# A change to a kernel

A Trainium2 kernel in raw Bass. Each change is traced through the code before it is run; then its result is given, and at the end why.

## The inputs

The reference program's inputs, by name, type and shape:

~~~text
x: float32 [2, 512, 1024]
ctx_4096: float32 [2, 1024, 1024]
L0_attn_Wqkv: float32 [1024, 768]
L0_attn_bqkv: float32 [768]
L0_attn_Wo: float32 [256, 1024]
L0_attn_bo: float32 [1024]
L0_xattn_x1_scale: float32 [1]
L0_xattn_x1_zp: float32 [1]
L0_xattn_x2_scale: float32 [1]
L0_xattn_x2_zp: float32 [1]
L0_ffn_c1_w: float32 [16, 1024]
L0_ffn_c2_w: float32 [3584, 16]
L0_ffn_w1: float32 [3584, 1024]
L0_ffn_w2t: float32 [3584, 1024]
~~~

## The kernel

This version passes the check below. Parts that the changes do not touch are left out, as marked.

~~~python
from contextlib import ExitStack
import concourse.bass as bass
from concourse import mybir
P = 128
F32 = mybir.dt.float32
F32R = mybir.dt.float32r
BF16 = mybir.dt.bfloat16
ALU = mybir.AluOpType
ACT = mybir.ActivationFunctionType
AX = mybir.AxisListType
KB = 1024
BANK = 512
U1_BANK = 4
RING = 6
EPS = 1e-5
WARM = 44
FLOOR = -2.0 ** 120
ROUND = 12582912.0
QMAX = 255.0
# ... lines 20 to 28 stand in the diff
    jobs += [("PT", 1, i) for i in range(4)]
    jobs += both("WO", 0) + both("WO", 1) + both("O", 1)
    for t in range(2, 6):
        jobs += both("WO", t)
    jobs += both("CB", 0) + both("WO", 6) + both("XA", 0) + both("WO", 7) + both("XA", 1) + both("CB", 1)
    for t in range(2, 7):
        jobs += both("XA", t)
    jobs += both("T3", 0) + both("T3", 1) + both("XA", 7)
    for t in range(2, 6):
        jobs += both("T3", t)
    jobs += [("U", 0)] + both("T3", 6) + both("T3", 7)
    return jobs
# ... lines 41 to 53 left out
HI_KINDS = ("T1", "Q", "V", "PT", "O", "T3")
def nth(*job):
    return JOBS.index(job)
def last_in(b):
    return max(n for n in range(NJ) if n % RING == b)
def nth_hi(*job):
# ... lines 60 to 66 stand in the diff
    TB = NT // NB
    KD = D // P
    HD = wqkv.shape[3]
    DC = HD // P
    RANK = c1.shape[2]
    SLOTS = P // RANK
    BLK = 64
    NG = c2.shape[0]
    GH = c2.shape[2]
    GJ = GH // P
    SB = TB * P
    SCALE = 1.0 / 16.0
    assert (D, NT, HD, GH, SB, HD ** 0.5) == (1024, 8, 256, BANK // 2, BANK, 1 / SCALE)
    base = (nc.sbuf_base + 31) // 32 * 32
    def at(name, kb, shape, dt):
        t = nc.alloc_sbuf_tensor_at(name, shape, dt, offset=base + int(kb * KB))
        size = 2 if dt == BF16 else 4
        for d in shape[1:]:
            size *= d
        assert base + int(kb * KB) + size <= nc.sbuf_usable_end, name
        return t
# ... lines 88 to 93 stand in the diff
    q_hi, q_lo, k_hi, k_lo, v_hi, v_lo = (
        [at(f"{n}{b}", 144 + 24 * b + 4 * i, [P, TB, HD] if n[0] == "v" else [P, DC, SB], F32R) for b in range(NB)]
        for i, n in enumerate(("q_hi", "q_lo", "k_hi", "k_lo", "v_hi", "v_lo")))
    xn = at("xn", 192, [P, 2, D], F32)
    ctx_raw = at("ctx_raw", 48, [P, 2, D], F32)
    ctx_slot = [ctx_raw[:, 0, :], ctx_raw[:, 1, :], xn[:, 0, :], xn[:, 1, :]]
    probs = at("probs", 56, [P, TB, SB], F32)
    q2 = [at("q2_0", 32, [P, KD, D], BF16), at("q2_1", 96, [P, KD, D], BF16)]
    pT_hi = at("pT_hi", 64, [P, TB, SB], F32R)
    pT_lo = at("pT_lo", 72, [P, TB, SB], F32R)
    oT_hi = [at(f"oT_hi{b}", kb, [P, DC, SB], F32R) for b, kb in enumerate((80, 56))]
    oT_lo = [at(f"oT_lo{b}", kb, [P, DC, SB], F32R) for b, kb in enumerate((84, 60))]
# ... lines 106 to 117 left out
    H = KD // 2
# ... lines 119 to 139 left out
    bo_b = at("bo_b", 200, [P, D], F32)
# ... lines 141 to 149 left out
    id_f = small("id_f", [P, P], F32)
# ... lines 151 to 159 left out
    rstd = small("rstd", [P, NT], F32)
    nmr = small("nmr", [P, NT], F32)
# ... lines 162 to 176 left out
    with ExitStack() as ctx:
# ... lines 178 to 181 left out
        row_sum = {rnd: score_bank[0][:, (4 + rnd) * NT:(5 + rnd) * NT] for rnd in (1, 2)}
        u_bank = [bank[nth("U", 0) % RING], bank[U1_BANK]]
        c1_wide = c1_raw[:, :, :].rearrange("p k (o r) -> p k o r", o=1)
        q1T_bank = bank[7][:, :].bitcast(BF16)
        def sem(name):
# ... lines 187 to 192 stand in the diff
        Wo_loaded = sem("Wo_loaded")
        c1_loaded = sem("c1_loaded")
        c2_loaded = sem("c2_loaded")
        r_loaded = [sem(f"r_loaded{i}") for i in range(4)]
        w2_loaded = [sem(f"w2_loaded{j}") for j in range(2)]
# ... lines 198 to 203 left out
        mm_done = sem("mm_done")
        hi_done = sem("hi_done")
        bank_free = sem("bank_free")
        vec = sem("vec")
        mv_done = sem("mv_done")
        mean_ready = sem("mean_ready")
        var_done = sem("var_done")
        normed3 = sem("normed3")
        eps_ready = sem("eps_ready")
        root_table = sem("root_table")
# ... lines 214 to 219 stand in the diff
        W_lo_done = sem("W_lo_done")
        bo_added = sem("bo_added")
        nbias_ready = sem("nbias_ready")
        exp_done = sem("exp_done")
        Wo_hi_done = sem("Wo_hi_done")
# ... lines 225 to 261 left out
        unit_done = sem("unit_done")
        unit_added = sem("unit_added")
        def job_bank(*job):
            return bank[nth(*job) % RING]
        def job_pair(kind, a):
# ... lines 267 to 272 stand in the diff
            return t if rnd == 1 else TB + t
        def value_halves(b, i):
            first, second = (bank[7], job_bank("V", b, i)) if (b, i) == (0, 0) else 2 * (job_bank("V", b, i),)
            return first[:, 0:HD], second[:, HD:2 * HD]
        NU = 2 * NT
# ... lines 278 to 312 left out
        def _(sp):
            def load_x(*tiles):
                for t in tiles:
                    sp.dma_start(x[:, t, :], x_in[t]).then_inc(x_loaded[t], 16)
            def load_W(i, *halves):
                for h in halves:
                    k = slice(h * KD // 2, (h + 1) * KD // 2)
                    sp.dma_start(W_raw[:, i, k, :], wqkv[i][:, k, :]).then_inc(W_loaded[i][h], 16)
            load_x(0, 1)
            load_W(W_ORDER[0], 0, 1)
            load_x(2, 3)
            load_W(W_ORDER[1], 0, 1)
            for dst, src in ((bqk_s[:, :], bqk), (bv_b[:, :], bv.partition_broadcast(P)),
                             (bo_b[:, :], bo.partition_broadcast(P))):
                sp.dma_start(dst, src).then_inc(bias_loaded, 16)
# ... lines 328 to 336 stand in the diff
                sp.dma_start(ctx_slot[i % 4], ctx_in[i]).then_inc(ctx_loaded[i % 4], 16)
            def load_r(g, i):
                r, a = divmod(i, 2)
                sp.dma_start(raws[i][:, :, :].rearrange("p k m -> p (k m)"),
                             w1[g * GJ + r][:, a * BANK:(a + 1) * BANK]).then_inc(r_loaded[i], 16)
            def load_w2(g, j):
                sp.dma_start(w2_raw[:, j, :], w2[g * GJ + j]).then_inc(w2_loaded[j], 16)
            def load_c2(g):
                for i in range(SLOTS):
                    sp.dma_start(c2_raw[RANK * i:RANK * (i + 1), :], c2[g]).then_inc(c2_loaded, 16)
            sp.wait_ge(mm_done, nth("V", 1, 1) + 1)
            sp.dma_start(c1_raw[:, :, :], c1).then_inc(c1_loaded, 16)
            sp.wait_ge(mm_done, nth("O", 1, 1) + 1)
# ... lines 350 to 353 left out
            sp.wait_ge(mm_done, nth("CB", 1, 1) + 1)
            load_c2(0)
            sp.wait_ge(c2_done, 1)
            load_c2(1)
            def next_group(g, last):
                sp.wait_ge(hid_done, g * 4 + 4)
                for i in (2, 3, 0, 1):
                    load_r(g + 1, i)
                if not last:
                    sp.wait_ge(c2_done, g + 2)
                    load_c2(g + 2)
                sp.wait_ge(unit_done, g * NU + NU)
# ... lines 366 to 370 left out
            for p in range(1, NU - 2, 2):
                t = tile_order(NG - 1)[p // 2]
                sp.wait_ge(unit_added, (NG - 1) * NU + p + 1)
                sp.dma_start(out[t], x[:, t, :]).then_inc(stored, 16)
            t = tile_order(NG - 1)[NT - 1]
            for n in range(2):
                c = slice(n * BANK, (n + 1) * BANK)
                sp.wait_ge(unit_added, (NG - 1) * NU + NU - 1 + n)
                sp.dma_start(out[t][:, c], x[:, t, c]).then_inc(stored, 16)
            sp.wait_ge(stored, 16 * (NT + 1))
        @block.gpsimd
        def _(pool):
            nc.gpsimd.memset(id_f[:, :], 0.0).then_inc(ident_zeroed, 1)
            pool.wait_ge(ident_zeroed, 1)
            nc.gpsimd.affine_select(out=id_f[:, :], in_=id_f[:, :], compare_op=ALU.not_equal, fill=1.0,
                                    base=0, pattern=[[-1, P]], channel_multiplier=1).then_inc(ident_ready, 1)
            for n, i in enumerate(W_ORDER):
                for h in range(2):
                    if (n, h) == (0, 0):
                        pool.wait_ge(V_hi_done, 1)
                    else:
                        pool.wait_ge(W_hi_done, 2 * n + h)
                    k = slice(h * KD // 2, (h + 1) * KD // 2)
# ... lines 394 to 402 stand in the diff
                        pool.wait_ge(bo_added, NT)
                    pool.wait_ge(q2_done, KD * (b + 1))
                else:
                    pool.wait_ge(summing, b * (KD - 2) + i - 1)
                add = q2_sum[b][:, :].bitcast(F32) if i > 1 else q2[b][:, 0, :]
                nc.gpsimd.tensor_tensor(q2_sum[b][:, :], add, q2[b][:, i, :],
                                        ALU.add).then_inc(q2_summed if i == KD - 1 else summing, 1)
            def cut_Wo():
                pool.wait_ge(Wo_hi_done, 1)
                nc.gpsimd.tensor_tensor(Wo_lo[:, :, :], Wo_raw[:, :, :], Wo_hi[:, :, :].bitcast(F32),
                                        ALU.subtract).then_inc(Wo_lo_done, 1)
            for i in range(NB * KD):
                pool.wait_ge(ctx_rounded, i + 1)
                if i == KD:
                    add_q2(0, 1)
                    add_q2(0, 2)
                    pool.wait_ge(mm_done, nth("Q", 1, 3) + 1)
                nc.gpsimd.tensor_scalar(q2[i // KD][:, i % KD, :], ctx_slot[i % 4], -(ROUND + CENTRE), 1.0,
                                        ALU.add, ALU.mult).then_inc(q2_done, 1)
# ... lines 422 to 427 left out
            add_q2(0, 7)
            pool.wait_ge(c1_hi_done, 1)
            odd = c1_cut[:, :, :, :].rearrange("p k (a s) r -> p k a s r", s=2)[:, :, :, 1, :]
            nc.gpsimd.tensor_tensor(odd, c1_wide.to_broadcast([P, KD, SLOTS // 2, RANK]), odd.bitcast(F32),
                                    ALU.subtract).then_inc(c1_done, 1)
# ... lines 433 to 439 stand in the diff
                pool.wait_ge(rstd_ready, nth_chain(2, t) + 1)
                if t >= 4:
                    pool.wait_ge(mm_done, nth("T3", t - 4, 1) + 1)
                nc.gpsimd.tensor_scalar(xn3[t % 4][:, :], x[:, t, :], rstd[:, t:t + 1], nmr[:, t:t + 1], ALU.mult,
                                        ALU.add).then_inc(normed3, 1)
            def lo_A(g, i, raw, hi, lo):
                pool.wait_ge(A_hi_done, cuts_before(g) + (i + 1))
                nc.gpsimd.tensor_tensor(lo[:, :, :], raw[:, :, :], hi[:, :, :].bitcast(F32), ALU.subtract).then_inc(A_lo_done, 1)
            def lo_w2(g, j):
                pool.wait_ge(w2_hi_done, g * GJ + (j + 1))
                nc.gpsimd.tensor_tensor(w2_lo[:, j, :], w2_raw[:, j, :], w2_hi[:, j, :].bitcast(F32), ALU.subtract).then_inc(w2_lo_done, 1)
# ... lines 451 to 473 left out
            def lo_T(n, half):
                pool.wait_ge(T_hi_done, 2 * (1, 2, 4, 3).index(n) + half + 1)
                k = slice(2 * half, 2 * half + 2)
                nc.gpsimd.tensor_tensor(T_lo[n][:, k, :], T_raw[n][:, k, :], T_hi[n][:, k, :].bitcast(F32),
                                        ALU.subtract).then_inc(T_lo_done, 1)
# ... lines 479 to 536 left out
        def _(act):
            def roots(rnd, t):
# ... lines 539 to 542 left out
                else:
                    act.wait_ge(mv_done, s.stop if rnd == 0 else NT + s.stop - TB)
                nc.scalar.activation(sdev[:, s], var[rnd][:, s] if on_act(rnd, t) else mv[:, s, 1], ACT.Sqrt, bias=eps,
                                     scale=4.0).then_inc(sdev_ready, 1)
            def variance(rnd, t):
# ... lines 548 to 551 left out
                nc.scalar.activation(spread[:, n % 2, :], x[:, t, :], ACT.Square, bias=mean32[rnd][:, t:t + 1],
                                     scale=1.0 / 32.0, accum_out=var[rnd][:, t:t + 1]).then_inc(var_done, 1)
            def norm(rnd, t):
                act.wait_ge(rstd_ready, nth_chain(rnd, t) + 1)
                if rnd == 0 and t >= 2:
                    act.wait_ge(mm_done, nth("T1", t - 2, 1) + 1)
                if rnd == 1 and t < 2:
                    act.wait_ge(q2_done, 2 * KD - 1 + t)
                if rnd == 1 and t >= 2:
                    act.wait_ge(q1_done, t - 1)
                dst = xn[:, t % 2, :]
                mul, add = (qmul, qadd) if rnd == 1 else (rstd, nmr)
                func = ACT.Relu if rnd == 1 else ACT.Identity
                nc.scalar.activation(dst, x[:, t, :], func, bias=add[:, t:t + 1],
                                     scale=mul[:, t:t + 1]).then_inc(normed, 1)
            def hi_T(rnd, t, h):
                job = ("T1" if rnd == 0 else "T3", t, h)
                act.wait_ge(mm_done, nth(*job) + 1)
# ... lines 570 to 575 stand in the diff
                nc.scalar.activation(W_hi[:, i, k, :], W_raw[:, i, k, :], ACT.Copy).then_inc(W_hi_done, 1)
            def hi_Q(b, c):
                act.wait_ge(mm_done, nth("Q", b, c) + 1)
                if b == 0 and c == 0:
                    act.wait_ge(bias_loaded, 48)
# ... lines 581 to 583 left out
                nc.scalar.activation(dst[:, c % DC, :], job_bank("Q", b, c)[:, :], ACT.Identity,
                                     bias=bqk_s[:, c:c + 1], scale=1.0).then_inc(hi_done, 1)
            def hi_V(b, i):
                act.wait_ge(vbias_added, 2 * b + i + 1)
                if (b, i) == (0, 0):
                    for s, pv in enumerate(value_halves(0, 0)):
                        last = nc.scalar.activation(v_hi[0][:, s, :], pv, ACT.Copy)
                    last.then_inc(hi_done, 1)
                    return
                nc.scalar.activation(v_hi[b][:, 2 * i:2 * i + 2, :],
                                     job_bank("V", b, i)[:, :].rearrange("p (t d) -> p t d", t=2),
                                     ACT.Copy).then_inc(hi_done, 1)
            def exp(b, i):
                n = b * TB + i
                act.wait_ge(nbias_ready, n + 1)
                if b == 0 and i == 0:
                    act.wait_ge(mm_done, nth("V", 0, 1) + 1)
                if b == 1:
                    act.wait_ge(mm_done, nth("PT", 0, i) + 1)
                nc.scalar.activation(probs[:, i, :], job_bank("S", b, i)[:, :], ACT.Exp, bias=nbias[:, n:n + 1],
                                     scale=SCALE, accum_out=psum_row[:, n:n + 1]).then_inc(exp_done, 1)
            def hi_PT(b, i):
                act.wait_ge(mm_done, nth("PT", b, i) + 1)
                nc.scalar.activation(pT_hi[:, :, i * P:(i + 1) * P],
                                     job_bank("PT", b, i)[:, :].rearrange("p (k m) -> p k m", k=TB),
                                     ACT.Copy).then_inc(hi_done, 1)
            def hi_O(b, c):
                act.wait_ge(mm_done, nth("O", b, c) + 1)
                nc.scalar.activation(oT_hi[b][:, c, :], job_bank("O", b, c)[:, :], ACT.Copy).then_inc(hi_done, 1)
            def scale_ctx(i):
                act.wait_ge(ctx_loaded[i % 4], 16 * (i // 4 + 1))
                nc.scalar.activation(ctx_slot[i % 4], ctx_slot[i % 4], ACT.Relu, bias=qp[:, 3:4],
                                     scale=inv2).then_inc(ctx_scaled, 1)
            def copy_q1T(t):
                act.wait_ge(q1T_done, t + 1)
                if t >= 2:
                    act.wait_ge(mm_done, nth("XA", t - 2, 1) + 1)
                nc.scalar.activation(q1T[:, t % 2, :, :], q1T_bank.rearrange("p (k m) -> p k m", k=KD),
                                     ACT.Copy).then_inc(q1T_copied, 1)
# ... lines 623 to 632 left out
            def hi_A(g, i, src, slot):
                nc.scalar.activation(slot[:, :, :], src[:, :, :], ACT.Copy).then_inc(A_hi_done, 1)
            def plain_hi(g, i):
                if i == 0:
                    if g == 0:
                        act.wait_ge(mm_done, nth("O", 1, 1) + 1)
# ... lines 639 to 642 left out
            def hi_w2(g, j):
                act.wait_ge(w2_loaded[j], g * 16 + 16)
                if isinstance(g, int) and g == 0:
                    act.wait_ge(mm_done, nth("XA", NT - 1, 1) + 1)
                nc.scalar.activation(w2_hi[:, j, :], w2_raw[:, j, :], ACT.Copy).then_inc(w2_hi_done, 1)
            def hi_T_sum(n, half):
                act.wait_ge(T_summing, {1: 3, 2: 8, 4: 12, 3: 17}[n] + {1: 3, 2: 2, 4: 2, 3: 3}[n] * half)
                k = slice(2 * half, 2 * half + 2)
                nc.scalar.activation(T_hi[n][:, k, :], T_raw[n][:, k, :], ACT.Copy).then_inc(T_hi_done, 1)
            def copy_p1(g):
                act.wait_ge(prod_done, fast(g, 4, 0))
                nc.scalar.activation(p1, bank[0][:, :], ACT.Copy).then_inc(p1_copied, 1)
            def hi_u(b):
                if b == 0:
                    act.wait_ge(mm_done, nth("U", 0) + 1)
                else:
                    act.wait_ge(u1_done, 1)
                nc.scalar.activation(u_stack[:, b * SB:(b + 1) * SB], u_bank[b][:, :], ACT.Copy).then_inc(u_hi_done, 1)
# ... lines 661 to 667 left out
            def both(f, *a):
                f(*a, 0)
                f(*a, 1)
# ... lines 671 to 674 left out
            norm(0, 0)
            norm(0, 1)
            both(hi_T, 0, 0)
            hi_W(W_ORDER[0], 1)
            both(hi_T, 0, 1)
            roots(0, 2)
            hi_W(W_ORDER[1], 0)
            norm(0, 2)
            norm(0, 3)
            both(hi_T, 0, 2)
            hi_W(W_ORDER[1], 1)
# ... lines 686 to 705 stand in the diff
            for i in range(4):
                scale_ctx(i)
            for c in range(4):
                hi_Q(1, c)
                scale_ctx(2 * c + 4)
                scale_ctx(2 * c + 5)
            hi_V(1, 0)
# ... lines 713 to 715 left out
            hi_V(1, 1)
            act.wait_ge(mm_done, nth("V", 1, 1) + 1)
            act.dma_start(Wo_raw[:, :, :], wo).then_inc(Wo_loaded, 16)
# ... lines 719 to 722 left out
            nc.scalar.activation(Wo_hi[:, :, :], Wo_raw[:, :, :], ACT.Copy).then_inc(Wo_hi_done, 1)
# ... lines 724 to 732 left out
            nc.scalar.activation(c1_cut[:, :, :, :], c1_wide.to_broadcast([P, KD, SLOTS, RANK]),
                                 ACT.Copy).then_inc(c1_hi_done, 1)
# ... lines 735 to 832 left out
        def _(dve):
            chained = [0]
            def link(ins, off=0):
                chained[0] += 1
                ins.then_inc(vec, 1)
                dve.wait_ge(vec, chained[0] + off)
            def free(ins):
                ins.then_inc(bank_free, 1)
            def stats_of(t, kind=None):
                for n in range(2):
                    if kind:
                        dve.wait_ge(bank_free, nth(kind, t, n) + 1)
                    ins = nc.vector.bn_stats(stats[:, t, 6 * n:6 * n + 6], x[:, t, n * BANK:(n + 1) * BANK])
                link(ins)
                nc.vector.bn_aggr(mv[:, t, :], stats[:, t, :]).then_inc(mv_done, 1)
            def mean_of(rnd, kind, t):
                dve.wait_ge(bank_free, nth(kind, t, 1) + 1)
                nc.vector.tensor_scalar(mean32[rnd][:, t:t + 1], row_sum[rnd][:, t:t + 1], -1.0 / (32 * D), None,
                                        ALU.mult).then_inc(mean_ready, 1)
            def norm_scale(rnd, t):
# ... lines 853 to 862 left out
                if rnd == 1:
                    nc.vector.tensor_scalar(qmul[:, s], rstd_ps[:, s], inv1, None, ALU.mult)
                    link(nc.vector.scalar_tensor_tensor(nmr_ps[:, s], mean, minus, rstd_ps[:, s], ALU.mult, ALU.mult))
                    nc.vector.tensor_scalar(qadd[:, s], nmr_ps[:, s], inv1, qp[:, 1:2], ALU.mult,
                                            ALU.add).then_inc(rstd_ready, 1)
                else:
                    nc.vector.reciprocal(rstd[:, s], root[:, s])
                    nc.vector.scalar_tensor_tensor(nmr[:, s], mean, minus, rstd_ps[:, s], ALU.mult,
                                                   ALU.mult).then_inc(rstd_ready, 1)
            def lo_T(rnd, t, halves=(0, 1)):
                for h in halves:
                    job = ("T1" if rnd == 0 else "T3", t, h)
                    dve.wait_ge(hi_done, nth_hi(*job) + 1)
                    k, m = slice(4 * h, 4 * h + 4), slice((t % TB) * P, (t % TB + 1) * P)
# ... lines 877 to 882 stand in the diff
                free(nc.vector.scalar_tensor_tensor(
                    lo[b][:, c % DC, :], job_bank("Q", b, c)[:, :], bqk_s[:, c:c + 1],
                    hi[b][:, c % DC, :].bitcast(F32), ALU.add, ALU.subtract))
            def lo_V(b, i):
                dve.wait_ge(mm_done, nth("V", b, i) + 1)
                if (b, i) == (0, 0):
                    for pv in value_halves(0, 0):
                        last = nc.vector.tensor_tensor(pv, pv, bv_b[:, :], ALU.add)
                    last.then_inc(vbias_added, 1)
                    dve.wait_ge(hi_done, nth_hi("V", 0, 0) + 1)
                    for s, pv in enumerate(value_halves(0, 0)):
                        last = nc.vector.tensor_tensor(v_lo[0][:, s, :], pv, v_hi[0][:, s, :].bitcast(F32), ALU.subtract)
                    free(last)
                    return
                pv = job_bank("V", b, i)[:, :].rearrange("p (t d) -> p t d", t=2)
                nc.vector.tensor_tensor(
                    pv, pv, bv_b[:, :].rearrange("p (o d) -> p o d", o=1).to_broadcast([P, 2, HD]),
                    ALU.add).then_inc(vbias_added, 1)
                dve.wait_ge(hi_done, nth_hi("V", b, i) + 1)
                free(nc.vector.tensor_tensor(v_lo[b][:, 2 * i:2 * i + 2, :], pv,
                                             v_hi[b][:, 2 * i:2 * i + 2, :].bitcast(F32), ALU.subtract))
            def maxima(b):
                for i in range(TB):
                    n = b * TB + i
                    dve.wait_ge(mm_done, nth("S", b, i) + 1)
                    link(nc.vector.reduce_max(smax[:, n:n + 1], job_bank("S", b, i)[:, :], AX.X))
                    nc.vector.tensor_scalar(nbias[:, n:n + 1], smax[:, n:n + 1], -SCALE, None,
                                            ALU.mult).then_inc(nbias_ready, 1)
# ... lines 911 to 925 left out
            def add_WO(t):
                dve.wait_ge(bo_added, t + 1)
                dve.wait_ge(mm_done, nth("WO", t, 1) + 1)
                if on_act(1, t):
                    nc.vector.scalar_tensor_tensor(x[:, t, :], job_pair("WO", t), pinv[:, t:t + 1], x[:, t, :], ALU.mult,
                                                   ALU.add, accum_out=row_sum[1][:, t:t + 1]).then_inc(bank_free, 2)
                    mean_of(1, "WO", t)
                else:
                    nc.vector.scalar_tensor_tensor(x[:, t, :], job_pair("WO", t), pinv[:, t:t + 1], x[:, t, :], ALU.mult,
                                                   ALU.add).then_inc(bank_free, 2)
            def round_ctx(i):
                r = ctx_slot[i % 4]
                dve.wait_ge(ctx_scaled, i + 1)
# ... lines 939 to 945 stand in the diff
                    dve.wait_ge(mm_done, nth("CB", b, n) + 1)
                    free(nc.vector.tensor_scalar(corr[:, b, n * BANK:(n + 1) * BANK], job_bank("CB", b, n)[:, :],
                                                 cs, None, ALU.mult))
            def row_biases():
                dve.wait_ge(q1_done, NT)
                nc.vector.tensor_scalar(rowbias[:, :], q1_sum[:, :], rb_mul, rb_add, ALU.mult,
                                        ALU.add).then_inc(rowbias_ready, 1)
            def add_XA(t):
                dve.wait_ge(corr_added, t + 1)
                dve.wait_ge(mm_done, nth("XA", t, 1) + 1)
                nc.vector.scalar_tensor_tensor(x[:, t, :], job_pair("XA", t), s12, x[:, t, :], ALU.mult, ALU.add,
                                               accum_out=row_sum[2][:, t:t + 1]).then_inc(bank_free, 2)
                mean_of(2, "XA", t)
            def lo_u(b):
                dve.wait_ge(u_hi_done, b + 1)
                for q in (1, 3):
                    quarter = slice(32 * q, 32 * q + 32)
                    lo = u_stack[quarter, b * SB:(b + 1) * SB]
                    ins = nc.vector.tensor_tensor(lo, u_bank[b][quarter, :], lo.bitcast(F32), ALU.subtract)
# ... lines 965 to 968 left out
            def cut_c2(g, off=0):
# ... lines 970 to 972 left out
                nc.vector.tensor_tensor(c2_stack[half, :], c2_raw[half, :], c2_stack[half, :].bitcast(F32),
                                        ALU.subtract).then_inc(c2_done, 1)
# ... lines 975 to 988 left out
            def lo_h(g, r, b):
                dve.wait_ge(h_hi_done, g * 4 + (c_order(g).index((r, b)) + 1))
                s = slice(b * SB, (b + 1) * SB)
                nc.vector.scalar_tensor_tensor(h_lo[:, r, s], bank[c_bank(g, r, b)][:, :], 0.0,
                                               h_hi[:, r, s].bitcast(F32), ALU.max, ALU.subtract).then_inc(h_lo_done, 1)
            def add_sum(dst, src, part):
                return nc.vector.tensor_tensor(dst, bank[src][:, :], part, ALU.add).then_inc(sum_done, 1)
# ... lines 996 to 1021 left out
            def add_unit(g, p):
# ... lines 1023 to 1025 left out
                if isinstance(g, int) and g == 0:
# ... lines 1027 to 1029 left out
                    nc.vector.scalar_tensor_tensor(x[:, t, c], bank[unit_banks(g)[p]][:, :], rowbias[:, t:t + 1],
                                                   x[:, t, c], ALU.add, ALU.add).then_inc(unit_added, 1)
                else:
                    nc.vector.tensor_tensor(x[:, t, c], bank[unit_banks(g)[p]][:, :], x[:, t, c],
                                            ALU.add).then_inc(unit_added, 1)
# ... lines 1035 to 1047 left out
            lo_T(0, 0, (0,))
            first_stats(3)
            lo_T(0, 0, (1,))
            norm_scale(0, 2)
            lo_T(0, 1)
            lo_T(0, 2)
            dve.wait_ge(bias_loaded, 48)
# ... lines 1055 to 1070 stand in the diff
            nc.vector.tensor_tensor(s12, qp[:, 0:1], qp[:, 2:3], ALU.mult)
            nc.vector.tensor_scalar(d1, qp[:, 1:2], -1.0, CENTRE, ALU.mult, ALU.add)
            link(nc.vector.tensor_scalar(d2, qp[:, 3:4], -1.0, CENTRE, ALU.mult, ALU.add))
            nc.vector.tensor_tensor(cs, s12, d1, ALU.mult)
            link(nc.vector.tensor_tensor(rb_mul, s12, d2, ALU.mult))
            nc.vector.scalar_tensor_tensor(rb_add, rb_mul, float(D), d1, ALU.mult, ALU.mult).then_inc(qp_ready, 1)
# ... lines 1077 to 1079 left out
            nc.vector.tensor_copy(id_b[:, :], id_f[:, :]).then_inc(id_b_ready, 1)
# ... lines 1081 to 1092 left out
            nc.vector.tensor_scalar(ones_r[:, :], id_f[:, :], 0.0, 1.0, ALU.mult, ALU.add).then_inc(ones_r_ready, 1)
# ... lines 1094 to 1210 left out
        def _(pe):
            def take_bank(*job):
                n = nth(*job)
                if n >= RING:
                    pe.wait_ge(bank_free, n - RING + 1)
            def made(*job):
                pe.wait_ge(bank_free, nth(*job) + 1)
            def split_mm(dst, pairs, between=lambda n: None, open_ended=False):
                for n, ((ah, al), (bh, bl)) in enumerate(pairs):
# ... lines 1220 to 1222 left out
                    last = nc.tensor.matmul(dst, al, bh, start=False, stop=n == len(pairs) - 1 and not open_ended)
                return last
            def transpose_norm(rnd, t):
                if rnd == 2:
                    pe.wait_ge(normed3, t + 1)
                else:
                    pe.wait_ge(normed, t + 1)
                for h in range(2):
                    job = ("T1" if rnd == 0 else "T3", t, h)
                    take_bank(*job)
                    for k in range(4):
                        c = slice((4 * h + k) * P, (4 * h + k + 1) * P)
# ... lines 1235 to 1240 stand in the diff
                for s in range(2):
                    if s == 0:
                        pe.wait_ge(V_hi_done, 1)
                    else:
                        take_bank("V", 0, 0)
                    pe.wait_ge(hi_done, nth_hi("T1", s, 1) + 1)
                    for k in range(KD):
                        if s == 0 and k == KD // 2:
                            pe.wait_ge(W_hi_done, 1)
                        nc.tensor.matmul(out[s], xT_hi[0][:, k, cols[s]], W_hi[:, 2, k, :], start=k == 0, stop=False)
                for h in range(2):
                    pe.wait_ge(W_lo_done, h + 1)
                    for s in range(2):
                        for k in range(h * KD // 2, (h + 1) * KD // 2):
                            nc.tensor.matmul(out[s], xT_hi[0][:, k, cols[s]], W_lo[:, 2, k, :], start=False, stop=False)
                for s in range(2):
                    made("T1", s, 1)
                    for k in range(KD):
                        last = nc.tensor.matmul(out[s], xT_lo[0][:, k, cols[s]], W_hi[:, 2, k, :], start=False,
                                                stop=k == KD - 1)
                    if s == 0:
                        between()
                last.then_inc(mm_done, 1)
            def project_qk(b, c):
# ... lines 1265 to 1270 stand in the diff
                          for k in range(KD)]).then_inc(mm_done, 1)
            def project_v(b, i, halfway=lambda: None):
                take_bank("V", b, i)
                def second_half(n):
                    if n == KD // 2:
                        pe.wait_ge(W_lo_done, 2)
                for s in range(2):
# ... lines 1278 to 1283 left out
                    last = split_mm(job_bank("V", b, i)[:, s * HD:(s + 1) * HD],
                                    [((xT_hi[b][:, k, m], xT_lo[b][:, k, m]), (W_hi[:, 2, k, :], W_lo[:, 2, k, :]))
                                     for k in range(KD)], second_half)
                last.then_inc(mm_done, 1)
            def scores(b, i):
# ... lines 1289 to 1292 left out
                split_mm(job_bank("S", b, i)[:, :],
                         [((q_hi[b][:, c, m], q_lo[b][:, c, m]), (k_hi[b][:, c, :], k_lo[b][:, c, :]))
                          for c in range(DC)]).then_inc(mm_done, 1)
            def transpose_probs(b, i):
                take_bank("PT", b, i)
                pe.wait_ge(exp_done, b * TB + i + 1)
                for k in range(TB):
                    last = nc.tensor.transpose(job_bank("PT", b, i)[:, k * P:(k + 1) * P],
                                               probs[:, i, k * P:(k + 1) * P], id_f[:, :])
                last.then_inc(mm_done, 1)
            def mix_values(b, c):
# ... lines 1304 to 1307 left out
                split_mm(job_bank("O", b, c)[:, :],
                         [((v_hi[b][:, k, m], v_lo[b][:, k, m]), (pT_hi[:, k, :], pT_lo[:, k, :]))
                          for k in range(TB)]).then_inc(mm_done, 1)
            def project_out(t):
# ... lines 1312 to 1316 left out
                for n in range(2):
                    take_bank("WO", t, n)
                    c = slice(n * BANK, (n + 1) * BANK)
                    split_mm(job_bank("WO", t, n)[:, :],
                             [((oT_hi[t // TB][:, d, m], oT_lo[t // TB][:, d, m]), (Wo_hi[:, d, c], Wo_lo[:, d, c]))
                              for d in range(DC)]).then_inc(mm_done, 1)
# ... lines 1323 to 1329 left out
            def transpose_q1(t):
# ... lines 1331 to 1333 left out
                for k in range(KD):
                    last = nc.tensor.transpose(q1T_bank[:, k * P:(k + 1) * P], q1[:, t % 4, k * P:(k + 1) * P],
                                               id_b[:, :])
                last.then_inc(q1T_done, 1)
            def quantised_product(t):
# ... lines 1339 to 1343 left out
                for n in range(2):
                    take_bank("XA", t, n)
                    for k in range(KD):
                        last = nc.tensor.matmul(job_bank("XA", t, n)[:, :], q1T[:, t % 2, k, :],
# ... lines 1348 to 1350 left out
            def rank_projection(b, between=lambda n: None):
# ... lines 1352 to 1358 left out
                for k in range(KD):
                    between(k)
                    for part in (xT_hi, xT_lo):
                        last = nc.tensor.matmul(u_bank[b][:, :], c1_cut[:, k].rearrange("p s r -> p (s r)"),
# ... lines 1363 to 1365 left out
            def score_pair(g, n):
# ... lines 1367 to 1378 left out
                for s in range(2):
                    t = 2 * pair_order(g)[n] + s
                    last = nc.tensor.matmul(score_bank[n % 2][:, s * GH:(s + 1) * GH], u_stack[:, t * P:(t + 1) * P],
                                            c2_stack[:, :], start=True, stop=True)
                last.then_inc(score_done, 1)
            def product(dst, hi, lo, B, first, closed=False, between=lambda n: None):
                B_hi, B_lo = B
                for k in range(H):
# ... lines 1387 to 1389 left out
                    last = nc.tensor.matmul(dst, lo[:, k, :], B_hi[:, k, :], start=False, stop=closed and k == H - 1)
                return last
            def hidden_mask(g, r, b, alone=False):
                pe.wait_ge(pick_ready, g * PAIRS + (pair_order(g).index(2 * b + 1) + 1))
                for i in range(TB):
                    last = nc.tensor.matmul(bank[c_bank(g, r, b)][:, i * P:(i + 1) * P],
# ... lines 1396 to 1457 left out
            def outputs(g, last_group=False):
                for p in range(NU):
# ... lines 1460 to 1466 left out
                    for j in range(GJ):
# ... lines 1468 to 1471 left out
                        last = nc.tensor.matmul(dst, h_lo[:, j, m], w2_hi[:, j, c], start=False, stop=j == GJ - 1)
                    last.then_inc(unit_done, 1)
                    if not last_group and p in (1, 4, 9, 13):
                        score_pair(g + 1, (1, 4, 9, 13).index(p))
            pe.wait_ge(ident_ready, 1)
            for i in range(WARM):
                nc.tensor.transpose(bank[7][:, (i % 4) * P:(i % 4 + 1) * P], id_f[:, :], id_f[:, :])
            transpose_norm(0, 0)
# ... lines 1480 to 1497 stand in the diff
            project_v(1, 1)
            for i in range(TB):
                transpose_probs(0, i)
            for i in range(TB):
# ... lines 1502 to 1562 left out
def kernel(x, ctx_4096, L0_attn_Wqkv, L0_attn_bqkv, L0_attn_Wo, L0_attn_bo, L0_xattn_x1_scale, L0_xattn_x1_zp,
# ... lines 1564 to 1568 left out
    wqkv, bqkv = np.asarray(L0_attn_Wqkv), np.asarray(L0_attn_bqkv)
    B, S, D = x.shape
    HD = D // 4
    nt, kd, ni = B * S // P, D // P, L0_ffn_w1.shape[0] // P
    c1, c2, w1, w2 = (np.asarray(a) for a in (L0_ffn_c1_w, L0_ffn_c2_w, L0_ffn_w1, L0_ffn_w2t))
# ... lines 1574 to 1579 stand in the diff
        "bv": bqkv[2 * HD:],
        "wo": np.asarray(L0_attn_Wo).reshape(HD // P, P, D).transpose(1, 0, 2),
        "bo": np.asarray(L0_attn_bo),
        "s1": np.asarray(L0_xattn_x1_scale), "z1": np.asarray(L0_xattn_x1_zp),
        "s2": np.asarray(L0_xattn_x2_scale), "z2": np.asarray(L0_xattn_x2_zp),
        "c1": c1.T.reshape(kd, P, rank).transpose(1, 0, 2),
        "c2": c2.reshape(-1, BANK // 2, rank).transpose(0, 2, 1),
        "w1": w1.reshape(ni, P, kd, P).transpose(0, 3, 2, 1).reshape(ni, P, D),
        "w2": w2.reshape(ni, P, D),
# ... lines 1589 to 1596 left out
~~~

## The check

Each version is built for the chip and then run in the instruction-level simulator with its race detector on. The run must end, and the outputs must be finite and agree with the reference within bounds. A version can fail by a data race, a semaphore race, a deadlock, NaN or inf, wrong values, a read of memory that it has not written, or a refusal by the build. The simulator fills memory that was never written with NaN and refuses most reads of bytes that still belong to an earlier tile. The race detector takes semaphore waits and drains, with what follows from them, as order. Queue order serves between TensorE's matmuls and transposes, except in the row-tile case below; on another engine it does not order a compute instruction's write after an earlier compute instruction's read, whatever the distance. It also counts as data races, when nothing orders them, two engines on one PSUM bank and 32-partition quadrant, reads included; two matmuls from different row tiles of one tiling mode into one bank and quadrant; and two Pool instructions in which different Q7 cores both read or both write the same 16 partitions, the cores being counted from each operand's start partition. A wait on an engine's compute instruction covers its earlier compute instructions. Most reads of SBUF or PSUM bytes last written under another tensor's name are refused, padding included.

## Change 1, to the kernel above

~~~diff
--- before.py
+++ after.py
@@ -20,9 +20,8 @@
 CENTRE = 128.0
 def job_order():
     both = lambda kind, a: [(kind, a, 0), (kind, a, 1)]
-    jobs = both("T1", 0) + both("T1", 1) + both("T1", 2) + [("V", 0, 0)] + both("T1", 3) + [("V", 0, 1)]
-    jobs += [("Q", 0, 0), ("Q", 0, 1)] + both("T1", 4) + [("Q", 0, 2)] + both("T1", 5)
-    jobs += [("Q", 0, 3)] + both("T1", 6) + both("T1", 7)
+    jobs = both("T1", 0) + both("T1", 1) + both("T1", 2) + [("V", 0, 0)] + both("T1", 3)
+    jobs += [("Q", 0, 0), ("R", 0), ("Q", 0, 1), ("R", 1), ("Q", 0, 2), ("Q", 0, 3), ("V", 0, 1)]
     jobs += [("S", 0, i) for i in range(4)]
     jobs += [("Q", 1, c) for c in range(4)] + both("V", 1)
     jobs += [("PT", 0, i) for i in range(4)] + [("S", 1, i) for i in range(4)] + both("O", 0)
@@ -60,7 +59,7 @@
     return sum(j[0] in HI_KINDS for j in JOBS[:nth(*job)])
 def nth_chain(rnd, t):
     return next(n for n, (r, first, count) in enumerate(CHAINS) if r == rnd and first <= t < first + count)
-def decoder_layer(nc, x_in, ctx_in, wqkv, bqk, bv, wo, bo, s1, z1, s2, z2, c1, c2, w1, w2, out):
+def decoder_layer(nc, x_in, xT_in, ctx_in, wqkv, bqk, bv, wo, bo, s1, z1, s2, z2, c1, c2, w1, w2, out):
     D = x_in.shape[2]
     NT = x_in.shape[0]
     NB = 2
@@ -88,6 +87,7 @@
     x = at("x", 0, [P, NT, D], F32)
     xT_hi = [at(f"xT_hi{b}", 32 + 32 * b, [P, KD, SB], F32R) for b in range(NB)]
     xT_lo = [at(f"xT_lo{b}", 48 + 32 * b, [P, KD, SB], F32R) for b in range(NB)]
+    xT_raw = at("xT_raw", 80, [P, KD, SB], F32)
     W_hi = at("W_hi", 96, [P, 3, KD, HD], F32R)
     W_lo = at("W_lo", 120, [P, 3, KD, HD], F32R)
     W_raw = at("W_raw", 168, [P, 3, KD, HD], F32)
@@ -187,6 +187,7 @@
             return ctx.enter_context(nc.semaphore(name))
         x_loaded = [sem(f"x_loaded{t}") for t in range(NT)]
         W_loaded = [[sem(f"W_loaded{i}_{h}") for h in range(2)] for i in range(3)]
+        xT_loaded = sem("xT_loaded")
         bias_loaded = sem("bias_loaded")
         qp_loaded = sem("qp_loaded")
         ctx_loaded = [sem(f"ctx_loaded{i}") for i in range(4)]
@@ -214,6 +215,9 @@
         sdev_ready = sem("sdev_ready")
         rstd_ready = sem("rstd_ready")
         normed = sem("normed")
+        xT_normed = sem("xT_normed")
+        xT_hi_done = sem("xT_hi_done")
+        xT_lo_done = sem("xT_lo_done")
         vbias_added = sem("vbias_added")
         W_hi_done = sem("W_hi_done")
         V_hi_done = sem("V_hi_done")
@@ -267,6 +271,8 @@
             n = nth(kind, a, 0) % RING
             assert n % 2 == 0 and nth(kind, a, 1) == nth(kind, a, 0) + 1
             return banks[:, n * BANK:(n + 2) * BANK]
+        def token_pair(p, h):
+            return (slice(None), slice(4 * h, 4 * h + 4), slice(2 * p * P, 2 * (p + 1) * P))
         def on_act(rnd, t):
             return rnd == 2 or rnd == 1 and t < TB
         def nth_var(rnd, t):
@@ -328,9 +334,10 @@
             load_x(4, 5)
             load_W(W_ORDER[2], 0, 1)
             load_x(6, 7)
+            sp.dma_start(xT_raw[:, :, :], xT_in).then_inc(xT_loaded, 16)
             for i, src in enumerate((s1, z1, s2, z2)):
                 sp.dma_start(qp[:, i:i + 1], src.partition_broadcast(P)).then_inc(qp_loaded, 16)
-            sp.wait_ge(mm_done, nth("T1", 7, 1) + 1)
+            sp.wait_ge(mm_done, nth("V", 0, 1) + 1)
             for i in range(NB * KD):
                 if i >= 4:
                     sp.wait_ge(q2_done, i - 3)
@@ -394,9 +401,24 @@
                     nc.gpsimd.tensor_tensor(W_lo[:, i, k, :], W_raw[:, i, k, :], W_hi[:, i, k, :].bitcast(F32),
                                             ALU.subtract).then_inc(W_lo_done, 1)
             pool.wait_ge(bias_loaded, 48)
-            for t in range(NT):
-                pool.wait_ge(normed, t + 1)
-                nc.gpsimd.tensor_tensor(x[:, t, :], x[:, t, :], bo_b[:, :], ALU.add).then_inc(bo_added, 1)
+            def add_bo(*tiles):
+                for t in tiles:
+                    if t < TB:
+                        pool.wait_ge(normed, t + 1)
+                    else:
+                        pool.wait_ge(mv_done, t + 1)
+                    nc.gpsimd.tensor_tensor(x[:, t, :], x[:, t, :], bo_b[:, :], ALU.add).then_inc(bo_added, 1)
+            def lo_xT(p):
+                for h in range(2):
+                    pool.wait_ge(xT_hi_done, 2 * p + h + 1)
+                    at_pair = token_pair(p, h)
+                    nc.gpsimd.tensor_tensor(xT_lo[1][at_pair], xT_raw[at_pair], xT_hi[1][at_pair].bitcast(F32),
+                                            ALU.subtract).then_inc(xT_lo_done, 1)
+            add_bo(0, 1, 2, 3)
+            lo_xT(0)
+            add_bo(4)
+            lo_xT(1)
+            add_bo(5, 6, 7)
             def add_q2(b, i):
                 if i == 1:
                     if b == 0:
@@ -433,7 +455,7 @@
             for i in range(1, KD):
                 add_q2(1, i)
             def add_corr(t):
-                pool.wait_ge(normed, NT + t + 1)
+                pool.wait_ge(normed, TB + t + 1)
                 pool.wait_ge(bank_free, nth("CB", t // TB, 1) + 1)
                 nc.gpsimd.tensor_tensor(x[:, t, :], x[:, t, :], corr[:, t // TB, :], ALU.add).then_inc(corr_added, 1)
             def norm3(t):
@@ -570,6 +592,14 @@
                 nc.scalar.activation(
                     xT_hi[t // TB][:, 4 * h:4 * h + 4, (t % TB) * P:(t % TB + 1) * P],
                     job_bank(*job)[:, :].rearrange("p (k m) -> p k m", k=4), ACT.Copy).then_inc(hi_done, 1)
+            def hi_xT(p):
+                for h in range(2):
+                    if h == 0:
+                        act.wait_ge(xT_normed, p + 1)
+                    else:
+                        act.wait_ge(bank_free, nth("R", p) + 1)
+                    at_pair = token_pair(p, h)
+                    nc.scalar.activation(xT_hi[1][at_pair], xT_raw[at_pair], ACT.Copy).then_inc(xT_hi_done, 1)
             def hi_W(i, h):
                 act.wait_ge(W_loaded[i][h], 16)
                 k = slice(h * KD // 2, (h + 1) * KD // 2)
@@ -686,20 +716,14 @@
             hi_V(0, 0)
             both(hi_T, 0, 3)
             both(hi_W, W_ORDER[2])
-            hi_V(0, 1)
             roots(0, 4)
-            norm(0, 4)
-            norm(0, 5)
             hi_Q(0, 0)
             hi_Q(0, 1)
-            both(hi_T, 0, 4)
-            norm(0, 6)
+            hi_xT(0)
             hi_Q(0, 2)
-            both(hi_T, 0, 5)
-            norm(0, 7)
+            hi_xT(1)
             hi_Q(0, 3)
-            both(hi_T, 0, 6)
-            both(hi_T, 0, 7)
+            hi_V(0, 1)
             for i in range(TB):
                 exp(0, i)
             act.wait_ge(qp_ready, 1)
@@ -877,6 +901,18 @@
                     free(nc.vector.tensor_tensor(
                         xT_lo[t // TB][:, k, m], job_bank(*job)[:, :].rearrange("p (k m) -> p k m", k=4),
                         xT_hi[t // TB][:, k, m].bitcast(F32), ALU.subtract))
+            def norm_xT(p):
+                dve.wait_ge(mm_done, nth("R", p) + 1)
+                dve.wait_ge(xT_loaded, 16)
+                row = job_bank("R", p)[:, :].rearrange("p (s o m) -> p s o m", s=2, o=1)
+                scale, shift = (row[:, s].to_broadcast([P, 4, 2 * P]) for s in range(2))
+                for h in range(2):
+                    part = xT_raw[token_pair(p, h)]
+                    link(nc.vector.tensor_tensor(part, part, scale, ALU.mult))
+                    last = nc.vector.tensor_tensor(part, part, shift, ALU.add)
+                    if h == 0:
+                        last.then_inc(xT_normed, 1)
+                free(last)
             def lo_Q(b, c):
                 dve.wait_ge(hi_done, nth_hi("Q", b, c) + 1)
                 hi, lo = (q_hi, q_lo) if c < DC else (k_hi, k_lo)
@@ -939,7 +975,7 @@
                 nc.vector.tensor_scalar(r, r, QMAX, ROUND, ALU.min, ALU.add).then_inc(ctx_rounded, 1)
             def round_q1(t):
                 r = xn[:, t % 2, :]
-                dve.wait_ge(normed, NT + t + 1)
+                dve.wait_ge(normed, TB + t + 1)
                 nc.vector.tensor_scalar(r, r, QMAX, ROUND, ALU.min, ALU.add).then_inc(q1_rounded, 1)
             def copy_CB(b):
                 for n in range(2):
@@ -1055,16 +1091,14 @@
             lo_V(0, 0)
             lo_T(0, 3)
             first_stats(4, 5, 6, 7)
-            lo_V(0, 1)
             norm_scale(0, 4)
             lo_Q(0, 0)
+            norm_xT(0)
             lo_Q(0, 1)
-            lo_T(0, 4)
+            norm_xT(1)
             lo_Q(0, 2)
-            lo_T(0, 5)
             lo_Q(0, 3)
-            lo_T(0, 6)
-            lo_T(0, 7)
+            lo_V(0, 1)
             dve.wait_ge(qp_loaded, 64)
             nc.vector.reciprocal(inv1, qp[:, 0:1])
             nc.vector.reciprocal(inv2, qp[:, 2:3])
@@ -1235,6 +1269,15 @@
                         src = xn3[t % 4][:, c] if rnd == 2 else xn[:, t % 2, c]
                         last = nc.tensor.transpose(job_bank(*job)[:, k * P:(k + 1) * P], src, id_f[:, :])
                     last.then_inc(mm_done, 1)
+            def spread_rows(p):
+                pe.wait_ge(rstd_ready, nth_chain(0, TB) + 1)
+                take_bank("R", p)
+                for s, rows in enumerate((rstd, nmr)):
+                    for i in range(2):
+                        t, c = TB + 2 * p + i, (2 * s + i) * P
+                        last = nc.tensor.transpose(job_bank("R", p)[:, c:c + P],
+                                                   rows[:, t:t + 1].to_broadcast([P, P]), id_f[:, :])
+                last.then_inc(mm_done, 1)
             def first_values(between):
                 out = value_halves(0, 0)
                 cols = [slice(s * P, (s + 1) * P) for s in range(2)]
@@ -1265,6 +1308,8 @@
                 take_bank("Q", b, c)
                 if b == 0:
                     pe.wait_ge(W_lo_done, 2 * W_ORDER.index(c // DC) + 2)
+                    if c == 0:
+                        made("T1", TB - 1, 1)
                 m = slice((c % DC) * P, (c % DC + 1) * P)
                 split_mm(job_bank("Q", b, c)[:, :],
                          [((W_hi[:, c // DC, k, m], W_lo[:, c // DC, k, m]), (xT_hi[b][:, k, :], xT_lo[b][:, k, :]))
@@ -1480,18 +1525,16 @@
             transpose_norm(0, 1)
             first_values(lambda: transpose_norm(0, 2))
             transpose_norm(0, 3)
+            project_qk(0, 0)
+            spread_rows(0)
+            project_qk(0, 1)
+            spread_rows(1)
+            project_qk(0, 2)
+            project_qk(0, 3)
             project_v(0, 1)
-            project_qk(0, 0)
-            project_qk(0, 1)
-            transpose_norm(0, 4)
-            project_qk(0, 2)
-            transpose_norm(0, 5)
-            project_qk(0, 3)
-            transpose_norm(0, 6)
-            transpose_norm(0, 7)
             for i in range(TB):
                 scores(0, i)
-            made("T1", NT - 1, 1)
+            pe.wait_ge(xT_lo_done, 4)
             for c in range(4):
                 project_qk(1, c)
             project_v(1, 0)
@@ -1574,6 +1617,7 @@
     rank = c1.shape[0]
     laid = {
         "x_in": x.reshape(nt, P, D),
+        "xT_in": x[1].T.reshape(kd, P, S).transpose(1, 0, 2),
         "ctx_in": ctx.reshape(B * kd, P, D),
         "wqkv": wqkv.reshape(kd, P, 3, HD).transpose(2, 1, 0, 3),
         "bqk": bqkv[:2 * HD].reshape(2 * HD // P, P).T,
~~~

### Trace

1. The hunks in order.
- `job_order`: T1 tiles 4 to 7 go, R 0 and 1 arrive, V(0,1) moves after Q(0,3).
- Signature: adds `xT_in`. Allocation: `xT_raw` at 80 KiB, [P,8,512] F32, 16 KiB.
- Semaphores: `xT_loaded`, `xT_normed`, `xT_hi_done`, `xT_lo_done`. Helper: `token_pair`.
- SP: one load of `xT_raw`; the ctx wait becomes V(0,1).
- Pool: `add_bo` waits on `mv_done` for t>=4; `lo_xT`; `add_corr` index uses TB.
- ACT: `hi_xT`; reordered block; norms 4 to 7 removed.
- DVE: `norm_xT`; `round_q1` index uses TB; reordered block.
- PE: `spread_rows`; a `made` in `project_qk`; reordered calls; wait on `xT_lo_done` 4.
- Host: `xT_in` from `x[1].T`.

2. Job numbers. T1 0..2 are 0 to 5, V(0,0)=6, T1(3)=7,8, Q00=9, R0=10, Q01=11, R1=12, Q02=13, Q03=14, V01=15, S0=16. Before the change S0 was 22. The shift is 6 = RING, so every later job keeps its bank and the parity assert in `job_pair` holds. R0 is in bank 4, R1 in bank 0.

3. Does each counter follow that order?
- `mm_done` on PE: T1 0, T1 1, T1 2 inside `first_values`, V00, T1 3, Q00, R0, Q01, R1, Q02, Q03, V01. One increment per job, in order.
- `hi_done` on ACT: V00, T1 3, Q00, Q01, Q02, Q03, V01. R is not in `HI_KINDS`, and `nth_hi` skips it. It matches.
- `bank_free` on DVE: lo_V00, lo_T(3), lo_Q00, norm_xT(0), lo_Q01, norm_xT(1), lo_Q02, lo_Q03, lo_V01. It matches 9 to 15.
- `vbias_added`: V00 then V01 gives 1, 2, as `2 * b + i + 1` asks.

4. Is bank reuse safe? R0 takes bank 4 at `bank_free >= 5`, after T1(2,0) is freed. R1 takes bank 0 at 7, after V00 is freed. V01 (bank 3) waits 10, after Q00. S0 (bank 4) waits 11, which is `free(last)` of `norm_xT(0)`; only DVE read that bank. No two engines meet on a bank here.

5. `xT_raw` and `xT_lo[1]`: `48 + 32` is 80, so both cover 80 to 96 KiB. Is some byte read under the wrong name? `lo_xT(p)` writes `xT_lo[1][at_pair]` from `xT_raw[at_pair]`, the same elements in one instruction. After pair 0 is turned into `xT_lo`, later reads of `xT_raw` touch only other halves, or columns 256 to 511. DVE's pair 0 accesses and ACT's read come before Pool's write through `xT_hi_done`. PE reads `xT_lo[1]` only after `pe.wait_ge(xT_lo_done, 4)`, when all four parts carry that name. This closes.

6. First write of these bytes: the SP load comes at the start, and the other printed tenants (`oT_hi0` at 80, `oT_lo0` at 84) are written after O(0,...), which PE issues after V(1,1). PE's `xT_lo_done` wait brings DVE, ACT and Pool accesses before it. `xT_hi[1]` at 64 to 80 is followed by `pT_hi` and `pT_lo` after PT0, also behind V(1,1). Allocations in the left-out lines cannot be placed.

7. `norm_xT`: `dve.wait_ge(xT_loaded, 16)` is the full count of a single DMA. The multiply is linked, so the add sees its result. The next half writes k 4..7, disjoint from k 0..3. Operands: part [P,4,256] in SBUF; `row[:, s]` is [P,1,256] broadcast to [P,4,256] in PSUM. That is one PSUM input, which the Trainium skill's PSUM page allows for VectorE.

8. `spread_rows` values. `c = (2*s+i)*P` puts rstd for two tiles in columns 0 to 255 and nmr in 256 to 511, which is how `s=2` splits the row. Transposing a column broadcast along the free dimension gives out[j,m] = rstd[m] on every partition j, the row needed. The fp32 input matches the fp32 bank. Is the zero step on a PE operand legal? The Trainium skill describes later dims as step and count pairs without excluding 0; dim 0 still steps one row. The form rests on that encoding, a small remaining risk.

9. Are rstd and nmr ready and kept? PE waits `rstd_ready` on chain (0,4). The only round 0 `norm_scale` from tile 4 on is `norm_scale(0, 4)`, and old `norm(0, 7)` waited on `nth_chain(0, 7)`, so that chain reaches tile 7. The increment is on the nmr instruction, covering the reciprocal before it. The next writer, round 2 on DVE, follows DVE's own wait for `mm_done` R1, so the PE reads are finished.

10. Host layout: `x[1].T.reshape(kd,P,S).transpose(1,0,2)` gives feature k*128+p in [p,k,token], the layout that the tile transposes made. Tiles 4 to 7 are batch 1 since S=512. The value is x*rstd+nmr, rounded twice instead of once, an fp32-level difference. The call that passes the inputs is left out; in `laid` the key stands second, as in the signature.

11. ACT `hi_xT(p)`: h=0 waits `xT_normed` p+1, incremented once per p after the h=0 add. h=1 waits `bank_free` 11, then 13, each the last add. `bank_free` rises on DVE alone throughout this stretch, so no second increment can meet the wait.

12. `add_bo` for t>=4: could Pool change `x` while it is still read? Round 0's norms of those tiles are gone. The remaining reader is `bn_stats`, and `mv_done` t+1 comes from the later `bn_aggr`; `roots` uses the same tile count. The body of `first_stats` is left out, but that count must hold for `roots`. x_loaded is reached through DVE. For t<4 the four `normed` increments still cover ACT's reads.

13. `normed` now ends round 0 at 4. `round_q1` and `add_corr` use `TB + t + 1`, correct for round 1's first tile at 5. Uses in left-out lines are not visible.

14. ctx DMA waits `mm_done >= 16`: all PE reads of `xT_lo[0]` (48 to 64) and of `xn` are before it. The q2[0] writes over `xT_hi[0]` follow from it. `exp(0,0)` writes `probs` at 56 after `mm_done` V01 = 16, and V01 is now the last reader of `xT_lo[0]` in block 0.

15. Does Q00 see tile 3? Formerly V01 came first; now `made("T1", TB - 1, 1)` waits `bank_free >= 9`, which covers xT_lo and, via `hi_done`, xT_hi.

16. Deadlock search. ACT `roots(0,4)` waits mv_done 8, given by DVE before `norm_scale(0,4)`. PE R0 waits rstd_ready, which DVE issues before lo_Q00. DVE norm_xT(0) waits PE R0. ACT issues hi_Q01 before hi_xT(0), so DVE's lo_Q01 is fed. PE Q02 waits W_lo_done 6 and bank_free 8; Pool's W loop needs `V_hi_done`, then ACT's `hi_W`, placed before hi_Q. Pool's lo_xT(1) waits only on ACT, and add_bo(4) on DVE. PE's `xT_lo_done` 4 follows S jobs that need nothing from Pool's later work. The chain runs through.

17. Weighing. No certain fault stands. The riskiest access is Pool's write of `xT_lo[1]` over `xT_raw`, closed by `pool.wait_ge(xT_hi_done, 2 * p + h + 1)` and PE's wait for 4. What remains is the zero-step transpose operand and unseen uses of `normed` or T1 tiles above 3. The forecast is a pass.

Verdict before the run: it passes the check (chance of passing: 85 in 100).

### Result

The version passed the check.

## Why change 1 passed

A near version failed with a data race:

~~~text
RaceCondition: Single-core race (core 0)
READ(xT_hi0_50) without proper synchronization with prior op WRITE(xT_hi0_50) which is Activation instruction #20, but this READ is only synchronized with Activation instructions through #17.
Prior Instruction I-680 : ACT Activation wait:S[mm_done]>=8 out=[dt.float32r@xT_hi0_50_set+384:[[4096, 128], [512, 4], [1, 128]]] in=[dt.float32@bank_set+512:[[4096, 128], [1, 512]], 0, 1, 0] func=ActivationFunctionType.Copy  update:S[hi_done]++1
[cut]
~~~

From that version to this one:

~~~diff
--- before.py
+++ after.py
@@ -1309,4 +1309,6 @@
                 if b == 0:
                     pe.wait_ge(W_lo_done, 2 * W_ORDER.index(c // DC) + 2)
+                    if c == 0:
+                        made("T1", TB - 1, 1)
                 m = slice((c % DC) * P, (c % DC + 1) * P)
                 split_mm(job_bank("Q", b, c)[:, :],
~~~

The weakest place is `project_qk(0, 0)`, now the first job after `transpose_norm(0, 3)`. It reads `xT_hi[0][:, k, :]`, all 512 columns, while ACT writes tile 3's columns in `hi_T(0, 3, h)`. The order comes from `made("T1", TB - 1, 1)`. T1(3,1) is job 8, so PE waits `bank_free >= 9`. DVE makes that increment in `lo_T`, after waiting on `hi_done`, so both halves of `xT_hi` and `xT_lo` are written.

The near version lacks only those two lines. Its message names the ACT write at offset 384 (tile 3), four k rows, from bank offset 512 (bank 1), behind `mm_done >= 8`. That is T1(3,0), job 7. The read was ordered only through ACT instruction 17. Without the line, PE has `take_bank`, `bank_free >= 4`, and the `W_lo_done` wait. The latter likely reaches only the `hi_W` that precedes `hi_V(0, 0)` and tile 3. The message cuts off the reader; Q(0,0) is likely, since the added wait acts just before its matmuls.

In the kernel before the change, `project_v(0, 1)` ran first on PE. It likely held the wait for tile 3 in its left-out lines. The deciding rule comes from the check's stated terms and the message: a cross-engine read needs a semaphore path from its write.

The trace in hindsight. Step 15 decided it: moving V(0,1) behind Q(0,0) likely took away an earlier wait (it would stand in left-out lines), and `bank_free >= 9` restores the order for both halves. Step 17 named the `xT_raw` and `xT_lo[1]` overlap as riskiest, while the near run shows the tile 3 wait as a proven need.

The pass settles for the simulator and build the zero-step transpose operand of step 8 and the unseen uses of `normed` in step 13. A chip run of that operand is not run. Steps 9, 12 and 16 leaned on left-out lines: the chain table, the body of `first_stats`, and `W_ORDER`, on which "W_lo_done 6" for Q(0,2) depends.

To carry over. When a change reorders jobs on the reading engine, check which waits the formerly earlier job supplied, and that the new first reader waits for every tile that its access spans.
